# Two-layer perceiver cross-attention with mixture-of-experts and quantised convolutional feed-forward

A Trainium2 kernel in raw Bass, and a series of changes to it. Each change is traced through the code, then its result is given.

The kernel pipelines 16 sequences through the stages P, A, M, B and F, which start at offsets 0, 1, 2, 3 and 4, so up to five sequences are in flight in one iteration. `timeline` lays the tasks of an iteration out in slots. Every engine walks that same list: iterations 0 to 4 and 16 to 19 are unrolled, and 5 to 15 run in a `Fori` loop. Most float32 operands are split into a high and a low float16 half and multiplied in three passes into the PSUM banks, two of which, `bX0` and `bX1`, are shared by many tasks. Order between engines comes from counting semaphores, most of whose bounds `Iteration.at`, `x0_at` and `x1_at` compute, and order inside the Vector and Pool queues comes mostly from `drain`.

## The inputs

The reference program's inputs, by name, type and shape:

~~~text
x: float32 [16, 112, 256]
ctx_1024: float32 [16, 375, 256]
mask_BxS2_bk0: bool [16, 375]
g_xattn: float32 [2]
g_ffn: float32 [2]
L0_xattn_kv_gate: float32 []
L0_xattn_gamma_media: float32 [256]
L0_xattn_beta_media: float32 [256]
L0_xattn_gamma_lat: float32 [256]
L0_xattn_beta_lat: float32 [256]
L0_xattn_Wq: float32 [256, 512]
L0_xattn_Wk: float32 [256, 512]
L0_xattn_Wv: float32 [256, 512]
L0_xattn_Wout: float32 [512, 256]
L0_ffn_gate_w: float32 [8, 256]
L0_ffn_w1: float32 [8, 512, 256]
L0_ffn_w2: float32 [8, 256, 512]
L0_ffn_w3: float32 [8, 512, 256]
L1_xattn_g1: float32 [256]
L1_xattn_b1: float32 [256]
L1_xattn_g2: float32 [256]
L1_xattn_b2: float32 [256]
L1_xattn_Wq: float32 [256, 1024]
L1_xattn_Wkv: float32 [256, 2048]
L1_xattn_Wout: float32 [1024, 256]
L1_ffn_w1: float32 [1024, 256]
L1_ffn_conv_w: float32 [1024, 1, 3]
L1_ffn_conv_b: float32 [1024]
L1_ffn_w2: float32 [256, 1024]
~~~

## The kernel

This version passes the check below. Parts that the changes do not touch are left out, as marked.

~~~python
from contextlib import ExitStack
import concourse.bass as bass
from concourse import mybir
F32 = mybir.dt.float32
F16 = mybir.dt.float16
BF16 = mybir.dt.bfloat16
U8 = mybir.dt.uint8
ALU = mybir.AluOpType
ACT = mybir.ActivationFunctionType
AX = mybir.AxisListType
NSEQ, TOK, DIM = 16, 112, 256
CTX = 375
CT, CP = 3, 125
KEYS = TOK + CTX
KW = 488
KB = 2
HEADS, HD = 8, 64
PAIRS = 4
EXPERTS, EB = 8, 4
FB = 8
CHUNK = 512
WSCALE = 64.0
LN_EPS = 1e-5
MASKED = 1e30
ROUND = 12582912.0
QMAX = 127.0
QMIN_SCALE = 1e-5
JITTER = 0.02
L0_Q, L0_K, L0_V, L0_O = 0, 2, 4, 6
MOE0 = 8
MOE_CHUNKS = 6
L1_Q = MOE0 + EXPERTS * MOE_CHUNKS
L1_K, L1_V, L1_O = L1_Q + 4, L1_Q + 8, L1_Q + 12
CHUNKS = L1_Q + 16
SHIFT = 2
FFN_WORDS = (KB * FB * 128 + FB * DIM) // 2
V_GAMMA, V_BETA, V_GLAT, V_BLAT = 0, 2, 4, 6
V_CONVW, V_CONVB = 16, 16 + 3 * FB
NVEC = V_CONVB + FB
OFFSET = {"P": 0, "A": 1, "M": 2, "B": 3, "F": 4}
LOOP = (5, 16)
LAST = NSEQ + OFFSET["F"]
SLOTS = 26
UNITS = {"A": HEADS, "B": 2 * HEADS}
PAIR = {"A": PAIRS, "B": 2 * PAIRS}
GROUP = {"A": 1, "B": 2}
HALVES = {"M": 2 * EXPERTS}
class Iteration:
    def __init__(self, n, like):
        self.n, self.like = n, like
        self.on = {s for s, o in OFFSET.items() if o <= like < o + NSEQ}
        self.tasks = timeline(self.on)
        flat = [t for slot in self.tasks for t in slot]
        self.x0 = [t for t in flat if t[0] in ("q", "m_gate", "m_down")]
        self.x1 = [t for t in flat if t[0] in X1_TASKS]
        self.units = sum(UNITS[s] for s in "AB" if s in self.on)
    def at(self, per, local=0):
        if isinstance(self.n, int):
            past = {s: min(max(self.n - OFFSET[s], 0), NSEQ) for s in per}
            return max(0, sum(k * past[s] for s, k in per.items()) + local)
        slope = sum(per.values())
        return self.n * slope + (local - sum(k * OFFSET[s] for s, k in per.items()))
    def x0_at(self, task, local=1):
        return self.at(X0_PER, self.x0.index(task) + local)
    def x1_at(self, task, local=1):
        return self.at(X1_PER, self.x1.index(task) + local)
    def seq(self, stage):
        return self.n - OFFSET[stage]
    def group_of(self, unit):
        return self.pair_group(unit // 2)
    def pair_group(self, pair):
        if "A" in self.on:
            if pair < PAIRS:
                return 0, 0, pair
            pair -= PAIRS
        return 1, pair // PAIRS, pair % PAIRS
X1_TASKS = ("p_turn", "p_lat", "b_turn", "b_lat", "o_turn", "o_proj", "m_turn",
            "f_turn", "f_up", "f_max", "f_rate", "f_down")
X0_PER = {"A": PAIRS, "B": 2 * PAIRS, "M": 1 + EXPERTS}
X1_PER = {"P": 3, "B": 3 + 2, "A": 2, "M": 1, "F": 2 + 7}
def timeline(on):
    slots = [[] for _ in range(SLOTS + 2)]
    def put(slot, *task):
        slots[slot].append(task)
    pairs = sum(PAIR[s] for s in "AB" if s in on)
    early = "A" not in on
    if "M" in on:
        put(0, "m_norm")
        put(0 if early else 1, "m_turn")
    if "F" in on:
        put(0 if early else 1, "o_turn", "F")
        put(0 if early else 2, "o_proj", "F")
        put(0 if early else 2, "f_norm")
    if "B" in on:
        put(0 if early else 3, "b_norm")
        for kb in range(KB):
            put(0 if early else 4 + kb, "b_turn", kb)
        put(0 if early else 6, "b_lat")
    for p in range(pairs):
        slot = 2 * p - 1 if p else 0
        put(slot, "q", p)
        put(slot, "k", p)
        put(slot + 1 if p else 0, "v", p)
    if "M" in on:
        put(2, "m_gate")
        for h in range(2 * EXPERTS):
            slot = 3 + h * 21 // 16
            put(slot, "m_up", h)
            if h % 2 == 0 and h:
                put(slot, "m_down", h // 2 - 1)
        put(24, "m_down", EXPERTS - 1)
    if "F" in on:
        put(4, "f_turn")
        put(6, "f_up", 0)
        put(8, "f_act", 0)
        put(9, "f_up", 1)
        put(10, "f_max", 0)
        put(12, "f_act", 1)
        put(14, "f_max", 1)
        put(16, "f_rate")
        put(18, "f_down")
    if "A" in on:
        put(11, "o_turn", "A")
        put(12, "o_proj", "A")
    if "B" in on:
        first = HEADS if "A" in on else 0
        put(first + HEADS + 3, "o_turn", "B")
        put(first + HEADS + 4, "o_proj", "B")
    if "P" in on:
        put(13, "p_norm")
        for kb in range(KB):
# ... lines 132 to 134 left out
def build(nc, x_in, ctx_in, mask_in, weights_in, ffn_in, vectors_in, router_in, gates_in, out):
    with ExitStack() as stack:
        def sb(name, shape, dt=F32):
            return stack.enter_context(nc.sbuf_tensor(name, shape, dt))
        def ps(name):
            return stack.enter_context(nc.psum_tensor(name, [128, 512], F32))
        def sem(name):
            return stack.enter_context(nc.semaphore(name))
        W = sb("weights", [128, CHUNKS * CHUNK + FFN_WORDS])
        WH = W[:].bitcast(F16)
# ... lines 145 to 169 left out
        S = sb("scores", [128, 2, KEYS + 1])
        PR = sb("probs", [128, 2, 512], F16)
        PT = sb("probs_turned", [128, 2, 4, 128], F16)
        mask = {0: sb("mask_A", [TOK, KEYS + 1], BF16), 1: sb("mask_B", [TOK, KEYS + 1], BF16)}
        mask8 = sb("mask_bytes", [TOK, CTX], U8)
        rmin = sb("score_min", [128, 2])
        rsum = sb("prob_sums", [128, 3, HEADS])
# ... lines 177 to 190 left out
        xmT = sb("moe_in", [128, 2, KB, TOK], F16)
        act = sb("moe_hidden_f32", [128, 2 * TOK])
        aT = sb("moe_hidden", [128, 2, EB, 128], F16)
        lg = sb("logits", [TOK, EXPERTS])
        rk = sb("route_ranks", [TOK, 2, EXPERTS])
        one = sb("route_onehot", [TOK, 2, EXPERTS])
        sh = sb("route_shifted", [TOK, 2, EXPERTS])
        gk = sb("route_keep", [TOK, 2, EXPERTS])
        s2 = sb("logits_without_first", [TOK, EXPERTS])
        rsc = sb("route_scalars", [TOK, 8])
        dw = sb("dense_weights", [TOK, EXPERTS])
        hpad = sb("ffn_hidden_padded", [128, 4, TOK + 2])
        hact = sb("ffn_hidden", [128, FB, TOK])
        q2T = hpad[:].rearrange("p a b -> p (a b)").bitcast(F16)[:, 0:FB * TOK].rearrange(
            "p (k t) -> p k t", k=FB)
        xqT = sb("ffn_in_quantised", [128, KB, TOK], F16)
        rate = sb("ffn_rate", [128, TOK])
        fs = sb("ffn_scalars", [TOK, 8])
        xqh = sb("x_quantised", [TOK, DIM], F16)
        hact_flat = hact[:].rearrange("p a b -> p (a b)")
        kvb_flat = kv[1][:].rearrange("p a b c -> p (a b c)").bitcast(F32)
        staging = [hact_flat[:, 0:CHUNK], kvb_flat[:, 0:CHUNK], kvb_flat[:, CHUNK:2 * CHUNK]]
        bS, bT, bO, bK, bV, bH, bX0, bX1 = (ps(n) for n in (
            "bank_scores", "bank_turn", "bank_out", "bank_keys", "bank_values", "bank_hidden",
            "bank_x0", "bank_x1"))
        bT16 = bT[:].bitcast(F16)[:, 0:2 * 4 * TOK].rearrange("p (a t c) -> p a t c", a=2, t=4)
        bX1h = bX1[:].bitcast(F16)
        consts_set = sem("consts_set")
        zeros_set = sem("zeros_set")
        vectors_loaded = sem("vectors_loaded")
        gates_ready = sem("gates_ready")
        gates_scaled = sem("gates_scaled")
        w_loaded = [sem(f"weights_loaded_{i}") for i in range(3)]
        w_hi, w_split = sem("weights_hi"), sem("weights_split")
        raw_loaded = [sem(f"ffn_raw_loaded_{i}") for i in range(3)]
        raw_used = sem("ffn_raw_used")
        wsum_ready, wsum_spread, ffn_w_ready = sem("wsum_ready"), sem("wsum_spread"), sem("ffn_w_ready")
# ... lines 228 to 237 left out
        q_hi = sem("q_hi")
        scores_ready, scores_masked = sem("scores_ready"), sem("scores_masked")
        probs_ready, probs_split = sem("probs_ready"), sem("probs_split")
        probs_turned, turned_copied = sem("probs_turned"), sem("turned_copied")
# ... lines 242 to 245 left out
        up_ready, tanh_ready = sem("up_ready"), sem("tanh_ready")
        gated, act_split = sem("gated"), sem("act_split")
        x0_filled, x0_drained = sem("x0_filled"), sem("x0_drained")
        x1_filled, x1_drained = sem("x1_filled"), sem("x1_drained")
        xq_ready = sem("xq_ready")
# ... lines 251 to 253 left out
        def w(chunk, part, col, n):
            at = (2 * chunk + part) * CHUNK + col
            return WH[:, at:at + n]
        def layer_chunks(layer, group):
            if layer == 0:
                return L0_Q, L0_K, L0_V, L0_O, 1
            return L1_Q + group, L1_K + group, L1_V + group, L1_O + 2 * group, 2
        PASSES = ((0, 0), (0, 1), (1, 0))
        def every_iteration(eng, body, between):
            for n in range(LOOP[0]):
                between(n)
                body(Iteration(n, n))
            with eng.Fori(LOOP[0], LOOP[1]) as n:
                body(Iteration(n, LOOP[0]))
            for n in range(LOOP[1], LAST):
                body(Iteration(n, n))
        block = stack.enter_context(nc.Block())
        @block.sync
        def _(sp):
# ... lines 273 to 275 left out
            def load_p(it):
                b = it.seq("P")
                sp.wait_ge(x1_ready, it.at({"A": 1}, 1 if "A" in it.on else 0))
                if "B" in it.on:
                    sp.wait_ge(x1_drained, it.x1_at(("b_turn", KB - 1)))
                elif it.like > 0:
                    before = Iteration(it.n - 1, it.like - 1)
                    sp.wait_ge(x1_drained, before.x1_at(("p_turn", KB - 1)))
                sp.dma_start(xa[:], x_in[b]).then_inc(p_loaded, 16)
                sp.dma_start(ctxb[0:CP], ctx_in[b].rearrange("(t p) d -> p t d", p=CP)).then_inc(p_loaded, 16)
                sp.dma_start(mask8[:], mask_in[b].to_broadcast([TOK, CTX])).then_inc(p_loaded, 16)
            def load_b(it):
                b = it.seq("B")
                before = Iteration(it.n - 1, it.like - 1 if isinstance(it.n, int) else it.like)
                last = ("p_turn", KB - 1) if "P" in before.on else ("b_turn", KB - 1)
                sp.wait_ge(x1_drained, before.x1_at(last))
                sp.dma_start(ctxb[0:CP], ctx_in[b].rearrange("(t p) d -> p t d", p=CP)).then_inc(b_loaded, 16)
                sp.dma_start(mask8[:], mask_in[b].to_broadcast([TOK, CTX])).then_inc(b_loaded, 16)
            def body(it):
                if "B" in it.on:
                    load_b(it)
                for slot in it.tasks:
                    for task in slot:
                        if task[0] == "p_norm":
                            load_p(it)
                        if task[0] == "f_down":
                            sp.wait_ge(out_ready, it.at({"F": 1}, 1))
                            sp.dma_start(out[it.seq("F")], xf[:]).then_inc(stored, 16)
            def between(n):
                if n == 1:
                    for i, (a, b) in enumerate(((0, MOE0), (MOE0, L1_Q), (L1_Q, CHUNKS))):
                        sp.dma_start(W[:, (a + SHIFT) * CHUNK:(b + SHIFT) * CHUNK],
                                     weights_in[:, a * CHUNK:b * CHUNK]).then_inc(w_loaded[i], 16)
                if n == 3:
                    for c in range(16):
                        if c >= 3:
                            sp.wait_ge(raw_used, c - 2)
                        sp.dma_start(staging[c % 3], ffn_in[:, (c % 8) * CHUNK:(c % 8 + 1) * CHUNK])\
                            .then_inc(raw_loaded[c % 3], 16)
            every_iteration(sp, body, between)
            sp.wait_ge(stored, 16 * NSEQ)
        @block.gpsimd
        def _(pool):
# ... lines 319 to 346 left out
                    pool.tensor_scalar(r[:, 4:5], r[:, 4:5], LN_EPS, None, ALU.add)
                    pool.drain()
                    pool.tensor_tensor(r[:, 4:5], r[:, 4:5], minus_half[:, 0:1], ALU.pow)
                    pool.drain()
                    last = pool.tensor_tensor(r[:, c:c + 1], r[:, c:c + 1], r[:, 4:5], ALU.mult)
                last.then_inc(rstd_ready[stage], 1)
            def body(it):
                for slot in it.tasks:
                    for task in slot:
                        name = task[0]
                        if name in ("p_norm", "b_norm"):
                            rstd(name[0].upper(), it, CT + 1, True)
                        elif name in ("m_norm", "f_norm"):
                            rstd(name[0].upper(), it, 1, False)
                        elif name == "m_up":
                            h = task[1]
                            m0 = 2 * (h % 2)
                            f = act[:].rearrange("p (m t) -> p m t", m=2)
                            made = pool.to_reg(it.at(HALVES, h + 1))
                            if h >= 2:
                                multiplied = pool.to_reg(it.x0_at(("m_down", h // 2 - 1)))
                            pool.wait_ge(zeros_set, 1)
                            if h >= 2:
                                pool.wait_ge(x0_filled, multiplied)
                            pool.wait_ge(gated, made)
                            pool.tensor_copy(aT[:, 0, m0:m0 + 2, 0:TOK], f)
                            pool.drain()
                            pool.tensor_tensor(aT[:, 1, m0:m0 + 2, 0:TOK], f, aT[:, 0, m0:m0 + 2, 0:TOK],
                                               ALU.subtract).then_inc(act_split, 1)
            every_iteration(pool, body, lambda n: None)
        @block.scalar
        def _(act_e):
            act_e.wait_ge(vectors_loaded, 48)
            act_e.activation(tgate[:], gates[:, 0:4], ACT.Tanh).then_inc(gates_ready, 1)
            def split_weights(a, b):
                for c in range(a, b):
                    act_e.wait_ge(w_split, max(0, c - SHIFT + 1))
                    act_e.activation(w(c, 0, 0, CHUNK), W[:, (c + SHIFT) * CHUNK:(c + SHIFT + 1) * CHUNK],
                                     ACT.Copy, scale=WSCALE).then_inc(w_hi, 1)
            def split_experts():
                with act_e.Fori(0, EXPERTS) as e:
                    for i in range(MOE_CHUNKS):
                        c = e * MOE_CHUNKS + (MOE0 + i)
                        act_e.wait_ge(w_split, c - (SHIFT - 1))
                        act_e.activation(WH[:, bass.ds(c * (2 * CHUNK), CHUNK)],
                                         W[:, bass.ds((c + SHIFT) * CHUNK, CHUNK)],
                                         ACT.Copy, scale=WSCALE).then_inc(w_hi, 1)
            def between(n):
                if n == 1:
                    act_e.wait_ge(w_loaded[0], 16)
                    split_weights(0, MOE0)
                if n == 2:
                    act_e.wait_ge(w_loaded[1], 16)
                    split_experts()
                if n == 3:
                    act_e.wait_ge(w_loaded[2], 16)
                    split_weights(L1_Q, CHUNKS)
            def turned_copy(it, k):
                act_e.wait_ge(probs_turned, it.at(UNITS, k + 1))
                act_e.wait_ge(values_summed, it.at(UNITS, k))
                act_e.activation(PT[:, :, :, 0:TOK], bT16, ACT.Copy).then_inc(turned_copied, 1)
            def exp(it, k):
                layer, group, _ = it.group_of(k)
                g = layer + group
                act_e.wait_ge(scores_masked, it.at(UNITS, k + 1))
                act_e.activation(S[0:TOK, k % 2, 0:KEYS], S[0:TOK, k % 2, 0:KEYS], ACT.Exp,
                                 bias=rmin[0:TOK, k % 2:k % 2 + 1], scale=-1.0,
                                 accum_out=rsum[0:TOK, g, k % HEADS:k % HEADS + 1]).then_inc(probs_ready, 1)
            def part(it, task):
                name = task[0]
                if name == "q":
                    p = task[1]
                    act_e.wait_ge(x0_filled, it.x0_at(task))
                    act_e.wait_ge(scores_ready, it.at(UNITS, 2 * p - 2))
                    for h in range(2):
                        r = slice(64 * h, 64 * h + 64)
# ... lines 423 to 425 left out
                elif name == "k":
                    p = task[1]
                    act_e.wait_ge(k_ready, it.at(PAIR, p + 1))
                    act_e.wait_ge(scores_ready, it.at(UNITS, 2 * p - 2))
                    act_e.activation(kT[:, p % 2, 0, :], bK[:, 0:KW], ACT.Copy, scale=1 / WSCALE)\
                        .then_inc(k_hi, 1)
                elif name == "v":
                    p = task[1]
                    act_e.wait_ge(v_ready, it.at(PAIR, p + 1))
                    act_e.wait_ge(values_summed, it.at(UNITS, 2 * p - 2))
                    act_e.activation(vN[:, p % 2, 0], bV[:].rearrange("p (t d) -> p t d", t=4), ACT.Copy,
                                     scale=1 / WSCALE).then_inc(v_hi, 1)
                elif name in ("p_turn", "b_turn"):
                    layer, kb = int(name == "b_turn"), task[1]
                    stage = "PB"[layer]
                    act_e.wait_ge(x1_drained, it.x1_at(task))
                    act_e.activation(kv[layer][:, kb, 0, TOK:KEYS], wide[:, 0:CTX], ACT.Copy)\
                        .then_inc(kv_hi[layer], 1)
                elif name in ("p_lat", "b_lat"):
# ... lines 445 to 453 left out
                elif name == "o_turn":
                    act_e.wait_ge(x1_filled, it.x1_at(task))
                    act_e.activation(oT[:, 0, :, 0:TOK], bX1[:, 0:4 * TOK].rearrange("p (m t) -> p m t", m=4),
                                     ACT.Copy).then_inc(o_hi, 1)
                elif name == "m_turn":
                    act_e.wait_ge(x1_drained, it.x1_at(task))
                    act_e.activation(xmT[:, 0], xmF[:], ACT.Copy).then_inc(moe_hi, 1)
# ... lines 461 to 463 left out
                elif name == "m_up":
                    h = task[1]
                    act_e.wait_ge(up_ready, it.at(HALVES, h + 1))
                    act_e.wait_ge(act_split, it.at(HALVES, h))
                    act_e.activation(act[:], bH[:, 0:2 * TOK], ACT.Tanh, scale=0.5 / WSCALE).then_inc(tanh_ready, 1)
                elif name == "f_up":
# ... lines 470 to 482 left out
            def body(it):
                for s, slot in enumerate(it.tasks):
                    k = s - 1
                    if 0 <= k < it.units:
                        exp(it, k)
                    for task in slot:
                        part(it, task)
                    if 1 <= k <= it.units:
                        turned_copy(it, k - 1)
            every_iteration(act_e, body, between)
        @block.tensor
        def _(pe):
            pe.wait_ge(consts_set, 2)
            pe.wait_ge(zeros_set, 1)
            def proj_q(it, p):
                layer, group, j = it.pair_group(p)
                wq, _, _, _, step = layer_chunks(layer, group)
                pe.wait_ge(x0_drained, it.x0_at(("q", p), 0))
                n = 0
                for kb in range(KB):
                    for a, b in PASSES:
                        rhs = latq[:, kb, b, :] if layer == 0 else kv[1][:, kb, b, 0:TOK]
                        last = pe.matmul(bX0[:, 0:TOK], w(wq + kb * step, a, 128 * j, 128), rhs,
                                         start=n == 0, stop=n == 5)
                        n += 1
                last.then_inc(x0_filled, 1)
            def proj_k(it, p):
                layer, group, j = it.pair_group(p)
                _, wk, _, _, step = layer_chunks(layer, group)
                pe.wait_ge(k_split, it.at(PAIR, p))
                n = 0
                for kb in range(KB):
                    for a, b in PASSES:
                        last = pe.matmul(bK[:, 0:KW], w(wk + kb * step, a, 128 * j, 128),
                                         kv[layer][:, kb, b, 0:KW], start=n == 0, stop=n == 5)
                        n += 1
                last.then_inc(k_ready, 1)
# ... lines 520 to 533 left out
            def scores(it, k):
                p, h = k // 2, k % 2
                pe.wait_ge(x0_drained, it.x0_at(("q", p)))
                pe.wait_ge(k_split, it.at(PAIR, p + 1))
                pe.wait_ge(scores_masked, it.at(UNITS, k))
                for n, (a, b) in enumerate(PASSES):
                    last = pe.matmul(bS[:, 0:KW], qT[:, p % 2, h, a, :], kT[:, p % 2, b, :],
                                     start=n == 0, stop=n == 2)
                last.then_inc(scores_ready, 1)
            def turn_probs(it, k):
                pe.wait_ge(probs_split, it.at(UNITS, k + 1))
                pe.wait_ge(turned_copied, it.at(UNITS, k))
                for a in range(2):
                    for t in range(4):
                        last = pe.transpose(bT16[:, a, t, :], PR[0:TOK, a, 128 * t:128 * t + 128],
                                            idh[0:TOK, 0:TOK])
                last.then_inc(probs_turned, 1)
            def sum_values(it, k):
                p, h = k // 2, k % 2
                pe.wait_ge(turned_copied, it.at(UNITS, k + 1))
                pe.wait_ge(v_split, it.at(PAIR, p + 1))
                if k % HEADS == 0:
# ... lines 556 to 564 left out
            def group_of_task(it, stage):
                if stage == "A":
                    return 0, 0, it.at(GROUP, 1)
                if stage == "B":
                    return 1, 0, it.at(GROUP, 2 if "A" in it.on else 1)
                return 1, 1, it.at(GROUP, 0)
            def part(it, task):
# ... lines 572 to 589 left out
                elif name in ("p_lat", "b_lat", "m_turn"):
                    stage = name[0].upper()
                    pe.wait_ge(norm_ready[stage], it.at({stage: 1 if stage == "M" else 2},
                                                        1 if stage == "M" else 2))
                    for kb in range(KB):
# ... lines 595 to 613 left out
                elif name == "m_gate":
                    pe.wait_ge(x0_drained, it.x0_at(task, 0))
                    pe.wait_ge(x1_drained, it.x1_at(("m_turn",)))
                    for kb in range(KB):
                        last = pe.matmul(bX0[0:TOK, 0:EXPERTS], xmF[:, kb, :], router[:, kb, :],
                                         start=kb == 0, stop=kb == 1)
                    last.then_inc(x0_filled, 1)
                elif name == "m_up":
                    h = task[1]
                    e = h // 2
                    if h == 0:
                        pe.wait_ge(moe_ready, it.at({"M": 1}, 1))
                    pe.wait_ge(gated, it.at(HALVES, h))
                    first = MOE0 + MOE_CHUNKS * e
                    for i in range(4):
# ... lines 629 to 637 left out
                elif name == "m_down":
                    e = task[1]
                    pe.wait_ge(x0_drained, it.x0_at(task, 0))
                    pe.wait_ge(act_split, it.at(HALVES, 2 * e + 2))
                    first = MOE0 + MOE_CHUNKS * e + 4
                    n = 0
                    for m in range(EB):
                        for a, b in PASSES:
                            last = pe.matmul(bX0[:, 0:DIM], aT[:, a, m, :],
                                             w(first + m // 2, b, DIM * (m % 2), DIM), start=n == 0, stop=n == 11)
                            n += 1
                    last.then_inc(x0_filled, 1)
                elif name == "f_turn":
                    pe.wait_ge(xq_ready, it.at({"F": 1}, 1))
# ... lines 652 to 681 left out
            def between(n):
                if n == 1:
                    pe.wait_ge(w_split, MOE0)
                if n == 2:
                    pe.wait_ge(w_split, L1_Q)
                if n == 3:
                    pe.wait_ge(wsum_ready, 1)
                    pe.matmul(bS[:, 0:2], ones[:].to_broadcast([128, 128]), wtot[:], start=True,
                              stop=True).then_inc(wsum_spread, 1)
                    pe.wait_ge(w_split, CHUNKS)
                    pe.wait_ge(ffn_w_ready, 1)
            def body(it):
                for s, slot in enumerate(it.tasks):
                    k = s - 1
                    if 0 <= k < it.units:
                        scores(it, k)
                    if 2 <= k <= it.units + 1:
                        sum_values(it, k - 2)
                    for task in slot:
                        part(it, task)
                    if 1 <= k <= it.units:
                        turn_probs(it, k - 1)
            every_iteration(pe, body, between)
        @block.vector
        def _(dve):
            for t in (qT, PR, PT, oT, aT, kv[0], kv[1]):
                dve.memset(t[:], 0.0)
            for m in (mask[0], mask[1], hpad):
                last = dve.memset(m[:], 0.0)
            last.then_inc(zeros_set, 1)
            dve.wait_ge(gates_ready, 1)
            dve.wait_ge(consts_set, 2)
            dve.tensor_scalar(tgs[:], tgate[:], 1 / WSCALE, None, ALU.mult).then_inc(gates_scaled, 1)
            dve.drain()
            def split_chunk(raw, hi, lo, c):
                dve.wait_ge(w_hi, c + 1)
                dve.scalar_tensor_tensor(lo, raw, WSCALE, hi, ALU.mult, ALU.subtract).then_inc(w_split, 1)
            def split_weights(a, b):
                for c in range(a, b):
                    split_chunk(W[:, (c + SHIFT) * CHUNK:(c + SHIFT + 1) * CHUNK], w(c, 0, 0, CHUNK),
                                w(c, 1, 0, CHUNK), c)
            def split_experts():
                with dve.Fori(0, EXPERTS) as e:
                    for i in range(MOE_CHUNKS):
                        c = e * MOE_CHUNKS + (MOE0 + i)
                        split_chunk(W[:, bass.ds((c + SHIFT) * CHUNK, CHUNK)],
                                    WH[:, bass.ds(c * (2 * CHUNK), CHUNK)],
                                    WH[:, bass.ds(c * (2 * CHUNK) + CHUNK, CHUNK)], c)
            def quantise_ffn_weights():
                for c in range(8):
                    dve.wait_ge(raw_loaded[c % 3], 16 * (c // 3 + 1))
                    dve.tensor_reduce(wabs[:, c:c + 1], staging[c % 3], AX.X, ALU.add,
                                      apply_absolute_value=True).then_inc(raw_used, 1)
                dve.drain()
                dve.tensor_reduce(wtot[:], wabs[:].rearrange("p (m c) -> p m c", m=2), AX.X, ALU.add)\
                    .then_inc(wsum_ready, 1)
                dve.wait_ge(wsum_spread, 1)
                dve.tensor_scalar(wmean[:], bS[:, 0:2], 1 / (FB * 128 * DIM), QMIN_SCALE, ALU.mult, ALU.max)
                dve.drain()
                dve.reciprocal(winv[:], wmean[:])
                dve.tensor_scalar(qfac[:, 0:1], wmean[:, 0:1], 1 / QMAX, None, ALU.mult)
                dve.tensor_scalar(qfac[:, 1:2], wmean[:, 1:2], 0.5 / QMAX, tgate[:, 3:4], ALU.mult, ALU.mult)
                dve.drain()
                for c in range(8, 16):
                    raw = staging[c % 3]
                    i = c - 8
                    dve.wait_ge(raw_loaded[c % 3], 16 * (c // 3 + 1))
                    dve.tensor_scalar(raw, raw, winv[:, i // 4:i // 4 + 1], ROUND, ALU.mult, ALU.add)
                    dve.drain()
                    dve.tensor_scalar(raw, raw, ROUND, -1.0, ALU.subtract, ALU.max)
                    dve.drain()
                    at = ffn0 + i * CHUNK
                    last = dve.tensor_scalar(WH[:, at:at + CHUNK], raw, 1.0, None, ALU.min)
                    last.then_inc(raw_used, 1)
                dve.drain()
                dve.memset(kv[1][:], 0.0).then_inc(ffn_w_ready, 1)
                dve.drain()
            def between(n):
                if n == 1:
                    split_weights(0, MOE0)
                if n == 2:
                    split_experts()
                if n == 3:
                    split_weights(L1_Q, CHUNKS)
                    quantise_ffn_weights()
            def mask_scores(it, k):
                layer = it.group_of(k)[0]
                made = dve.to_reg(it.at(UNITS, k + 1))
                dve.wait_ge(zeros_set, 1)
                dve.wait_ge(scores_ready, made)
                dve.tensor_tensor_reduce(out=S[0:TOK, k % 2, 0:KEYS], in0=bS[0:TOK, 0:KEYS],
                                         in1=mask[layer][:, 0:KEYS], scale=1.0, scalar=3.0e38,
                                         op0=ALU.add, op1=ALU.min,
                                         accum_out=rmin[0:TOK, k % 2:k % 2 + 1]).then_inc(scores_masked, 1)
            def split_probs(it, k):
                dve.wait_ge(probs_ready, it.at(UNITS, k + 1))
                dve.wait_ge(probs_turned, it.at(UNITS, k))
                dve.tensor_copy(PR[0:TOK, 0, 0:KEYS], S[0:TOK, k % 2, 0:KEYS])
                dve.drain()
                dve.tensor_tensor(PR[0:TOK, 1, 0:KEYS], S[0:TOK, k % 2, 0:KEYS], PR[0:TOK, 0, 0:KEYS],
                                  ALU.subtract).then_inc(probs_split, 1)
            def norm_out(it, k):
                layer, group, _ = it.group_of(k)
                dve.wait_ge(values_summed, it.at(UNITS, k + 1))
                dve.reciprocal(rinv[0:TOK, :], rsum[0:TOK, layer + group, :])
                dve.drain()
                dve.tensor_tensor(wide[0:TOK, :].rearrange("p (h d) -> p h d", h=HEADS),
                                  bO[0:TOK, :].rearrange("p (h d) -> p h d", h=HEADS),
                                  rinv[0:TOK, :].rearrange("p (h o) -> p h o", o=1).to_broadcast([TOK, HEADS, HD]),
                                  ALU.mult).then_inc(out_normed, 1)
            def stats(stage, x, col):
                dve.bn_stats(bn[0:TOK, col, :], x[:])
                dve.drain()
                return dve.bn_aggr(mv[stage][0:TOK, col, :], bn[0:TOK, col, :])
            def norm_kv(it, stage, x):
                layer = "PB".index(stage)
                loaded, each = (p_loaded, 48) if stage == "P" else (b_loaded, 32)
                dve.wait_ge(loaded, it.at({stage: each}, each))
                for t in range(CT):
# ... lines 801 to 805 left out
                dve.bn_aggr(mv[stage][0:TOK, CT, :], bn[0:TOK, CT, :]).then_inc(stats_ready[stage], 1)
                a, b = (MASKED, 0.0) if layer == 0 else (-MASKED, MASKED)
                dve.tensor_scalar(mask[layer][:, TOK:KEYS], mask8[:], a, b, ALU.mult, ALU.add)
                dve.wait_ge(rstd_ready[stage], it.at({stage: 1}, 1))
                r = rs[stage]
# ... lines 811 to 816 left out
            def norm_x(it, stage, x):
                stats(stage, x, 0).then_inc(stats_ready[stage], 1)
                dve.wait_ge(rstd_ready[stage], it.at({stage: 1}, 1))
                return dve.tensor_scalar(xn[:], x[:], mv[stage][0:TOK, 0, 0:1], rs[stage][0:TOK, 0:1],
                                         ALU.subtract, ALU.mult)
            def route(it, task):
                v1, v2 = rsc[:, 0:1], rsc[:, 1:2]
                dve.wait_ge(x0_filled, it.x0_at(task))
                dve.tensor_copy(lg[:], bX0[0:TOK, 0:EXPERTS]).then_inc(x0_drained, 1)
                dve.drain()
# ... lines 827 to 862 left out
            def quantise(dst, src, scale_col, tmp):
                dve.tensor_scalar(tmp, src, scale_col, ROUND, ALU.mult, ALU.add)
                dve.drain()
                return dve.tensor_scalar(dst, tmp, ROUND, None, ALU.subtract)
            def part(it, task):
# ... lines 868 to 896 left out
                elif name in ("p_turn", "b_turn"):
# ... lines 898 to 903 left out
                    dve.wait_ge(kv_hi[layer], it.at({stage: 3}, kb + 1))
                    dve.tensor_tensor(kv[layer][:, kb, 1, TOK:KEYS], wide[:, 0:CTX],
                                      kv[layer][:, kb, 0, TOK:KEYS], ALU.subtract)
                    dve.drain()
                elif name in ("p_lat", "b_lat"):
# ... lines 909 to 918 left out
                    n = KB * TOK
                    dve.tensor_scalar(wide[:, n:2 * n], wide[:, 0:n], gates[:, 4:5] if layer == 0 else 1.0,
                                      None, ALU.mult).then_inc(lat_ready[layer], 1)
                    dve.wait_ge(kv_hi[layer], it.at({stage: 3}, 3))
# ... lines 923 to 932 left out
                elif name == "o_proj":
# ... lines 934 to 940 left out
                    if task[1] == "A":
                        dve.memset(fs[:, 7:8], 0.0).then_inc(x1_ready, 1)
                elif name == "m_turn":
                    dve.wait_ge(x1_filled, it.x1_at(task))
                    dve.tensor_copy(xmF[:], bX1[:, 0:KB * TOK].rearrange("p (k t) -> p k t", k=KB))\
# ... lines 946 to 950 left out
                elif name == "m_up":
                    h = task[1]
                    n = 2 * TOK
                    dve.wait_ge(tanh_ready, it.at(HALVES, h + 1))
                    dve.scalar_tensor_tensor(act[:], act[:], 1.0, bH[:, 0:n], ALU.add, ALU.mult)
                    dve.drain()
                    dve.scalar_tensor_tensor(act[:], act[:], 0.5 / (WSCALE * WSCALE), bH[:, n:2 * n],
                                             ALU.mult, ALU.mult).then_inc(gated, 1)
                elif name == "m_down":
                    e = task[1]
                    dve.wait_ge(x0_filled, it.x0_at(task))
                    dve.scalar_tensor_tensor(xm[:], bX0[0:TOK, 0:DIM], dw[:, e:e + 1], (x1 if e == 0 else xm)[:],
                                             ALU.mult, ALU.add).then_inc(x0_drained, 1)
                    dve.drain()
                elif name == "f_norm":
                    norm_x(it, "F", xf)
                    dve.drain()
# ... lines 968 to 987 left out
                    dve.tensor_tensor(hpad[:, :, 1:TOK + 1], bX1[:, 0:4 * TOK].rearrange("p (m t) -> p m t", m=4),
                                      rate[:].rearrange("p (o t) -> p o t", o=1).to_broadcast([128, 4, TOK]),
                                      ALU.mult).then_inc(x1_drained, 1)
                    dve.wait_ge(conv_begun, it.at({"F": 2}, j + 1))
                    for tap in (1, 2):
                        for i in range(4):
                            b = 4 * j + i
                            c = V_CONVW + FB * tap + b
                            last = dve.scalar_tensor_tensor(hact[:, b, :], hpad[:, i, tap:tap + TOK], vec[:, c:c + 1],
                                                            hact[:, b, :], ALU.mult, ALU.add)
                        if tap == 1:
                            dve.drain()
                    last.then_inc(conv_done, 1)
                elif name == "f_act":
                    j = task[1]
                    dve.wait_ge(ffn_tanh, it.at({"F": 2}, j + 1))
                    dve.scalar_tensor_tensor(hact[:, 4 * j:4 * j + 4, :], hpad[:, :, 1:TOK + 1], 1.0,
                                             hact[:, 4 * j:4 * j + 4, :], ALU.add, ALU.mult).then_inc(ffn_act, 1)
                    dve.drain()
                elif name == "f_max":
                    j = task[1]
                    dve.wait_ge(x1_filled, it.x1_at(task))
                    dve.tensor_reduce(fs[:, 3 + j:4 + j], bX1[0:TOK, :], AX.X, ALU.max,
                                      apply_absolute_value=True).then_inc(x1_drained, 1)
                    if j == 1:
                        dve.drain()
                        dve.tensor_scalar(fs[:, 5:6], fs[:, 3:4], fs[:, 4:5], 2 * QMIN_SCALE, ALU.max, ALU.max)
                        dve.drain()
                        dve.reciprocal(fs[:, 6:7], fs[:, 5:6])
                        dve.tensor_scalar(fs[:, 5:6], fs[:, 5:6], qfac[0:TOK, 1:2], None, ALU.mult)
                        dve.drain()
                        dve.tensor_scalar(fs[:, 6:7], fs[:, 6:7], QMAX, None, ALU.mult).then_inc(rate_ready, 1)
                elif name == "f_rate":
                    dve.wait_ge(x1_filled, it.x1_at(task))
                    dve.tensor_copy(rate[:], bX1[:, 0:TOK]).then_inc(x1_drained, 1)
                    dve.drain()
                    dve.tensor_tensor(hact[:], hact[:],
# ... lines 1025 to 1047 left out
def kernel(x, ctx_1024, mask_BxS2_bk0, g_xattn, g_ffn, L0_xattn_kv_gate, L0_xattn_gamma_media,
# ... lines 1049 to 1051 left out
           L1_ffn_w1, L1_ffn_conv_w, L1_ffn_conv_b, L1_ffn_w2):
    import numpy as np
    import concourse.bacc as bacc
    from concourse.bass_utils import run_bass_kernel_spmd
    arr = np.asarray
    def rows(m):
        m = arr(m)
        return m.reshape(m.shape[0] // 128, 128, m.shape[1]).transpose(1, 0, 2)
    def flat(m):
        return rows(m).reshape(128, -1)
    inner = L1_xattn_Wq.shape[1]
    experts = []
    for e in range(L0_ffn_w1.shape[0]):
        experts += [flat(arr(L0_ffn_w1)[e].T), flat(arr(L0_ffn_w3)[e].T), flat(arr(L0_ffn_w2)[e].T)]
    weights = np.concatenate(
        [flat(L0_xattn_Wq), flat(L0_xattn_Wk), flat(L0_xattn_Wv), flat(L0_xattn_Wout)] + experts +
        [flat(L1_xattn_Wq), flat(arr(L1_xattn_Wkv)[:, :inner]), flat(arr(L1_xattn_Wkv)[:, inner:]),
         flat(L1_xattn_Wout)], axis=1)
    ffn = np.concatenate([flat(arr(L1_ffn_w1).T), flat(arr(L1_ffn_w2).T)], axis=1)
    def cols(v):
        v = arr(v)
        return v.reshape(-1, 128).T
    conv_w = arr(L1_ffn_conv_w)[:, 0, :]
    vectors = np.concatenate(
        [cols(v) for v in (L0_xattn_gamma_media, L0_xattn_beta_media, L0_xattn_gamma_lat,
                           L0_xattn_beta_lat, L1_xattn_g1, L1_xattn_b1, L1_xattn_g2, L1_xattn_b2)] +
        [cols(conv_w[:, t]) for t in range(3)] + [cols(L1_ffn_conv_b)], axis=1)
    gates = np.concatenate([arr(g_xattn), arr(g_ffn), arr(L0_xattn_kv_gate).reshape(1)]).reshape(1, 5)
    arrays = {
        "x": arr(x), "ctx": arr(ctx_1024), "mask": arr(mask_BxS2_bk0).reshape(NSEQ, 1, CTX),
        "weights": weights, "ffn_weights": ffn, "vectors": vectors,
        "router": rows(arr(L0_ffn_gate_w).T), "gates": gates,
    }
    arrays = {f"in_{k}": np.ascontiguousarray(v) for k, v in arrays.items()}
    nc = bacc.Bacc("TRN2", target_bir_lowering=False, num_devices=1)
    args = [nc.dram_tensor(k, v.shape, mybir.dt.from_np(v.dtype), kind="ExternalInput").ap()
            for k, v in arrays.items()]
    out = nc.dram_tensor("out_y", (NSEQ, TOK, DIM), F32, kind="ExternalOutput").ap()
    build(nc, *args, out)
    r = run_bass_kernel_spmd(nc, [arrays], core_ids=[0])
    return r.results[0]["out_y"]
~~~

## The check

Each version is built for the chip and then run in the instruction-level simulator with its race detector on. The run must end, and the outputs must be finite and agree with the reference within bounds. A version can fail by a data race (a PSUM bank conflict among them), a semaphore race, a deadlock, NaN or inf, wrong values, a read of memory that it has not written, or a refusal by the build. The simulator fills memory that was never written with NaN and refuses most reads of bytes that still belong to an earlier tile.

## Change 1, to the kernel above

~~~diff
--- before.py
+++ after.py
@@ -766,9 +766,7 @@
                     quantise_ffn_weights()
             def mask_scores(it, k):
                 layer = it.group_of(k)[0]
-                made = dve.to_reg(it.at(UNITS, k + 1))
-                dve.wait_ge(zeros_set, 1)
-                dve.wait_ge(scores_ready, made)
+                dve.wait_ge(scores_ready, it.at(UNITS, k + 1))
                 dve.tensor_tensor_reduce(out=S[0:TOK, k % 2, 0:KEYS], in0=bS[0:TOK, 0:KEYS],
                                          in1=mask[layer][:, 0:KEYS], scale=1.0, scalar=3.0e38,
                                          op0=ALU.add, op1=ALU.min,
~~~

The change drops the zeros_set wait from mask_scores and passes the scores_ready bound straight to wait_ge instead of through to_reg. Two things are to be checked: whether the start-up memsets of mask[0] and mask[1] are complete before mask_scores first reads them without that wait, and whether the scores_ready wait still holds the read of bS until unit k's matmuls have finished.

`mask[0]` and `mask[1]` are cleared by `dve.memset(m[:], 0.0)` on the Vector engine itself, in the loop whose last memset carries `then_inc(zeros_set, 1)`. Before `every_iteration`, the same queue runs the `tgs` multiply and then `dve.drain()`. The Trainium skill's PSUM page says that a drain waits for the engine to go fully idle. Every `mask_scores` is issued on that queue after this drain, so both masks are complete before the first read, with no semaphore needed.

`scores` issues three matmuls into `bS` and puts `then_inc(scores_ready, 1)` on the third, giving one increment per unit. Matmuls complete in program order, so that increment covers all three. The bound is k + 1 plus 8 per past A and 16 per past B; in the `Fori` it is 24n + (k + 1 - 56), the same expression that `to_reg` held. `split_probs` hands such an expression straight to `wait_ge` too.

In the other direction, `scores` waits `scores_masked` for k units before refilling `bS`. Both orders hold.

Verdict: it passes the check.

Result: the version passed the check.

## Change 2, to the kernel above

This one passes the check and is taken as given; a later change starts from it.

~~~diff
--- before.py
+++ after.py
@@ -1078,7 +1078,7 @@
         [cols(conv_w[:, t]) for t in range(3)] + [cols(L1_ffn_conv_b)], axis=1)
     gates = np.concatenate([arr(g_xattn), arr(g_ffn), arr(L0_xattn_kv_gate).reshape(1)]).reshape(1, 5)
     arrays = {
-        "x": arr(x), "ctx": arr(ctx_1024), "mask": arr(mask_BxS2_bk0).reshape(NSEQ, 1, CTX),
+        "x": arr(x), "ctx": arr(ctx_1024), "mask": arr(mask_BxS2_bk0).view(np.uint8).reshape(NSEQ, 1, CTX),
         "weights": weights, "ffn_weights": ffn, "vectors": vectors,
         "router": rows(arr(L0_ffn_gate_w).T), "gates": gates,
     }
~~~

## Change 3, on top of change 2

This one passes the check and is taken as given; some later changes start from it.

~~~diff
--- before.py
+++ after.py
@@ -206,6 +206,7 @@
         xqT = sb("ffn_in_quantised", [128, KB, TOK], F16)
         rate = sb("ffn_rate", [128, TOK])
         fs = sb("ffn_scalars", [TOK, 8])
+        xq = PR
         xqh = sb("x_quantised", [TOK, DIM], F16)
         hact_flat = hact[:].rearrange("p a b -> p (a b)")
         kvb_flat = kv[1][:].rearrange("p a b c -> p (a b c)").bitcast(F32)
@@ -766,9 +767,8 @@
                     quantise_ffn_weights()
             def mask_scores(it, k):
                 layer = it.group_of(k)[0]
-                made = dve.to_reg(it.at(UNITS, k + 1))
+                dve.wait_ge(scores_ready, it.at(UNITS, k + 1))
                 dve.wait_ge(zeros_set, 1)
-                dve.wait_ge(scores_ready, made)
                 dve.tensor_tensor_reduce(out=S[0:TOK, k % 2, 0:KEYS], in0=bS[0:TOK, 0:KEYS],
                                          in1=mask[layer][:, 0:KEYS], scale=1.0, scalar=3.0e38,
                                          op0=ALU.add, op1=ALU.min,
~~~

## Change 4, on top of change 3

~~~diff
--- before.py
+++ after.py
@@ -363,13 +363,10 @@
                             h = task[1]
                             m0 = 2 * (h % 2)
                             f = act[:].rearrange("p (m t) -> p m t", m=2)
-                            made = pool.to_reg(it.at(HALVES, h + 1))
+                            pool.wait_ge(gated, it.at(HALVES, h + 1))
                             if h >= 2:
-                                multiplied = pool.to_reg(it.x0_at(("m_down", h // 2 - 1)))
+                                pool.wait_ge(x0_filled, it.x0_at(("m_down", h // 2 - 1)))
                             pool.wait_ge(zeros_set, 1)
-                            if h >= 2:
-                                pool.wait_ge(x0_filled, multiplied)
-                            pool.wait_ge(gated, made)
                             pool.tensor_copy(aT[:, 0, m0:m0 + 2, 0:TOK], f)
                             pool.drain()
                             pool.tensor_tensor(aT[:, 1, m0:m0 + 2, 0:TOK], f, aT[:, 0, m0:m0 + 2, 0:TOK],
@@ -1003,7 +1000,6 @@
                     dve.wait_ge(ffn_tanh, it.at({"F": 2}, j + 1))
                     dve.scalar_tensor_tensor(hact[:, 4 * j:4 * j + 4, :], hpad[:, :, 1:TOK + 1], 1.0,
                                              hact[:, 4 * j:4 * j + 4, :], ALU.add, ALU.mult).then_inc(ffn_act, 1)
-                    dve.drain()
                 elif name == "f_max":
                     j = task[1]
                     dve.wait_ge(x1_filled, it.x1_at(task))
~~~

The change inlines and reorders the Pool waits in m_up, with gated first, and removes the drain that followed f_act's write of hact on the Vector engine. Two things are to be checked: whether every later Vector access to hact and hpad is ordered after f_act without that drain, and whether the gated, x0_filled and zeros_set waits all still precede the writes of aT.

`f_act` with j = 0 reads `hpad[:, :, 1:TOK + 1]` and writes blocks 0 to 3 of `hact`. `f_up` 1 updates blocks 4 to 7, and `f_rate` in slot 16 follows the drains in `f_max`'s `j == 1` branch in slot 14. So `hact` stays ordered.

`hpad` does not. `f_act` 0 is in slot 8 and `f_up` 1 in slot 9, whose `tensor_tensor` writes `hpad[:, :, 1:TOK + 1]`. At n = 19, the last iteration, only F is on and `it.units` is 0, so no `split_probs` with its `dve.drain()` falls between them. The write's inputs are `bX1` and `rate`, so `x1_filled` tells of PE's fill and not of `f_act`'s end, and the `conv_begun` wait stands after the write. The Trainium skill's VectorE page calls the flush after each op a start-to-start gap, not a data fence. The removed drain was the order.

On Pool, `gated`, `x0_filled` and `zeros_set` keep their bounds, and all still precede the `aT` writes. The overwrite of `hpad` is left unordered against `f_act`'s read.

Verdict: it fails with a data race.

Result: the version failed with a data race.

~~~text
RaceCondition: Single-core race (core 0)
WRITE(ffn_hidden_padded) without proper synchronization with prior op READ(ffn_hidden_padded) which is DVE instruction #5155, but this WRITE is only synchronized with DVE instructions through #5154.
Prior Instruction I-18676 : DVE TensorScalarPtr wait:S[ffn_tanh]>=31 out=[dt.float32@ffn_hidden_set:[[896, 128], [1, 448]]] in=[dt.float32@ffn_hidden_padded_set+1:[[456, 128], [114, 4], [1, 112]], 1, dt.float32@ffn_hidden_set:[[896, 128], [1, 448]]] op0=AluOpType.add reverse0=False op1=AluOpType.mult reverse1=False apply_transpose=False is_tensor_scalar_addr=False is_scalar_tensor_tensor=True is_tensor_tensor_scan=False negate_second_output=False  update:S[ffn_act]++1
[cut]
~~~

## Change 5, on top of change 1

~~~diff
--- before.py
+++ after.py
@@ -206,6 +206,7 @@
         xqT = sb("ffn_in_quantised", [128, KB, TOK], F16)
         rate = sb("ffn_rate", [128, TOK])
         fs = sb("ffn_scalars", [TOK, 8])
+        xq = PR
         xqh = sb("x_quantised", [TOK, DIM], F16)
         hact_flat = hact[:].rearrange("p a b -> p (a b)")
         kvb_flat = kv[1][:].rearrange("p a b c -> p (a b c)").bitcast(F32)
@@ -767,6 +768,7 @@
             def mask_scores(it, k):
                 layer = it.group_of(k)[0]
                 dve.wait_ge(scores_ready, it.at(UNITS, k + 1))
+                dve.wait_ge(zeros_set, 1)
                 dve.tensor_tensor_reduce(out=S[0:TOK, k % 2, 0:KEYS], in0=bS[0:TOK, 0:KEYS],
                                          in1=mask[layer][:, 0:KEYS], scale=1.0, scalar=3.0e38,
                                          op0=ALU.add, op1=ALU.min,
@@ -1001,7 +1003,6 @@
                     dve.wait_ge(ffn_tanh, it.at({"F": 2}, j + 1))
                     dve.scalar_tensor_tensor(hact[:, 4 * j:4 * j + 4, :], hpad[:, :, 1:TOK + 1], 1.0,
                                              hact[:, 4 * j:4 * j + 4, :], ALU.add, ALU.mult).then_inc(ffn_act, 1)
-                    dve.drain()
                 elif name == "f_max":
                     j = task[1]
                     dve.wait_ge(x1_filled, it.x1_at(task))
~~~

The change names PR also xq, adds a zeros_set wait after the scores_ready wait in mask_scores, and removes the drain at the end of the Vector engine's f_act. Two things are to be checked: whether f_act's write of hact is complete before f_rate reads it, and whether f_act's reads of hpad are finished before the next f_up overwrites that buffer.

`f_act` 1 writes blocks 4 to 7 of `hact` in slot 12, `f_max` 1 runs in slot 14 and `f_rate` reads all of `hact` in slot 16. The `j == 1` branch of `f_max` holds several `dve.drain()` calls, and a drain waits until the engine is idle. Both `f_act` writes are therefore complete before `f_rate`.

For `hpad` the distance is one slot: `f_act` 0 reads columns 1 to 112 of every row group in slot 8, and `f_up` 1 rewrites the same columns in slot 9. While A or B is on, attention units bring `split_probs` and its drain. B ends at n = 18 and F at n = 19, so in iteration 19 `it.units` is 0 and no unit runs. There `f_up` 1 waits for PE's fill of `bX1`, which is no completion of `f_act`, and reaches `conv_begun` only after its write.

The `zeros_set` wait concerns start-up memsets and `xq` emits nothing, so neither supplies the missing order. The write of `hpad` in iteration 19 races with the read that `f_act` still has in flight.

Verdict: it fails with a data race.

Result: the version failed with a data race.

~~~text
RaceCondition: Single-core race (core 0)
WRITE(ffn_hidden_padded) without proper synchronization with prior op READ(ffn_hidden_padded) which is DVE instruction #5155, but this WRITE is only synchronized with DVE instructions through #5154.
Prior Instruction I-18976 : DVE TensorScalarPtr wait:S[ffn_tanh]>=31 out=[dt.float32@ffn_hidden_set:[[896, 128], [1, 448]]] in=[dt.float32@ffn_hidden_padded_set+1:[[456, 128], [114, 4], [1, 112]], 1, dt.float32@ffn_hidden_set:[[896, 128], [1, 448]]] op0=AluOpType.add reverse0=False op1=AluOpType.mult reverse1=False apply_transpose=False is_tensor_scalar_addr=False is_scalar_tensor_tensor=True is_tensor_tensor_scan=False negate_second_output=False  update:S[ffn_act]++1
[cut]
~~~

## Change 6, on top of change 3

~~~diff
--- before.py
+++ after.py
@@ -102,6 +102,7 @@
         put(slot, "k", p)
         put(slot + 1 if p else 0, "v", p)
     if "M" in on:
+        put(1, "m_turn")
         put(2, "m_gate")
         for h in range(2 * EXPERTS):
             slot = 3 + h * 21 // 16
@@ -110,6 +111,7 @@
                 put(slot, "m_down", h // 2 - 1)
         put(24, "m_down", EXPERTS - 1)
     if "F" in on:
+        put(3, "f_norm")
         put(4, "f_turn")
         put(6, "f_up", 0)
         put(8, "f_act", 0)
@@ -363,13 +365,10 @@
                             h = task[1]
                             m0 = 2 * (h % 2)
                             f = act[:].rearrange("p (m t) -> p m t", m=2)
-                            made = pool.to_reg(it.at(HALVES, h + 1))
+                            pool.wait_ge(gated, it.at(HALVES, h + 1))
                             if h >= 2:
-                                multiplied = pool.to_reg(it.x0_at(("m_down", h // 2 - 1)))
+                                pool.wait_ge(x0_filled, it.x0_at(("m_down", h // 2 - 1)))
                             pool.wait_ge(zeros_set, 1)
-                            if h >= 2:
-                                pool.wait_ge(x0_filled, multiplied)
-                            pool.wait_ge(gated, made)
                             pool.tensor_copy(aT[:, 0, m0:m0 + 2, 0:TOK], f)
                             pool.drain()
                             pool.tensor_tensor(aT[:, 1, m0:m0 + 2, 0:TOK], f, aT[:, 0, m0:m0 + 2, 0:TOK],
~~~

The change adds put calls to timeline for m_turn in slot 1 and f_norm in slot 3, and inlines and reorders the Pool waits in m_up. Two things are to be checked: whether the number of m_turn tasks per iteration agrees with X1_PER and the counts derived from it, and whether f_norm runs as often as the bounds on stats_ready and rstd_ready assume.

`timeline` still holds `put(0 if early else 1, "m_turn")`, and the diff adds `put(1, "m_turn")`. At n = 2, M's first iteration, A is on, so slot 1 holds `m_turn`, `q` 1, `k` 1 and `m_turn` again, while `X1_PER` counts `"M": 1`. `x1_at` uses `self.x1.index(task)`, which returns the first position, 0, for both. Past work is two P at 3 each and one A at 2, so both Vector waits ask for `x1_filled` >= 8 + 1 = 9.

PE's first `m_turn` brings the count to 9, and the Vector engine copies `bX1` into `xmF`. PE's second `m_turn` gets any `x1_at` bound from position 0 too, so it does not wait for that copy, and the Vector engine's second wait for 9 is already met. Both Vector reads of `bX1` are therefore unordered against PE's second transposes into that same bank. Two engines may not share a bank and quadrant at once.

`f_norm` is doubled too: `stats_ready["F"]` rises twice per iteration, while the `rstd_ready` bound allows one. That starts at n = 4, after the `bX1` clash. Pool's reordered waits keep their bounds. The unordered accesses to `bX1` come first.

Verdict: it fails with a data race.

Result: the version failed with a data race.

~~~text
PsumBankConflict: PSUM bank conflict (core 0): DVE READ(bank_x1) and the earlier PE WRITE(bank_x1) both use PSUM bank 7, partitions 0-31, and nothing orders them: the earlier instruction is PE instruction #415 and engine DVE is only synchronized with PE instructions through #401. Two engines may not access one 2048-byte PSUM bank within the same 32-partition quadrant at the same time, reads included and whether or not their bytes overlap (here partitions 0-127 on PE and 0-127 on DVE): the bank is one single-ported RAM per partition and the hardware does not arbitrate. On trn2 the NEFF runs to completion and NRT reports TRAINIUM_NC_ERROR_TYPE_PSUM_COLLISION (NRT_EXEC_COMPLETED_WITH_ERR, code 1004), a colliding read can return corrupted data and a colliding Activation or DVE write is mostly dropped; measured for every pairing of a PE write, an Activation read or write and a DVE read or write in one block, clean across quadrants and across banks. Order the two with a semaphore wait, or put them on different banks. (neuron-cc's scheduler fences such pairs, in a pass concourse does not run; Tile serializes the accesses to each PSUM bank.)
[cut]
~~~
